# A change to a kernel

A Trainium2 kernel in Tile for eight cores. Each change is traced through the code before it is run; then its result is given, and at the end why.

## The inputs

From the reference program:

~~~python
kernel_name = 'mk_seq_postln_d1_jaxref_r8_1ad984'
~~~

The reference program's inputs, by name, type and shape, before any split over the cores:

~~~text
L0_attn_x: bfloat16 [8, 512, 256]
L0_attn_Wq: bfloat16 [256, 256]
L0_attn_Wk: bfloat16 [64, 256]
L0_attn_Wv: bfloat16 [64, 256]
L0_attn_Wo: bfloat16 [256, 256]
L0_ffn_w_gate: bfloat16 [256, 1024]
L0_ffn_w_up: bfloat16 [256, 1024]
L0_ffn_w_down: bfloat16 [1024, 256]
~~~

## The kernel

This version passes the check below.

~~~python
import numpy as np
import ml_dtypes
import concourse.bass as bass
import concourse.tile as tile
from concourse import mybir
BF = mybir.dt.bfloat16
F32 = mybir.dt.float32
A = mybir.AluOpType
F = mybir.ActivationFunctionType
SCALE = 8.0 ** -0.5
EPS = 1e-5
S, D, H, G = 512, 256, 32, 8
SETS = [(0, 0), (0, 1), (0, 2), (1, 0), (1, 1), (1, 2), (2, 0), (2, 1)]
BLOCKS = [(0, 128), (128, 128), (256, 128), (384, 64), (448, 64)]
def input_shard_spec():
    return {"L0_attn_x": (("core_a", "core_b", "hbm"), None, None)}
def _consts():
    ident = np.eye(128, dtype=np.float32)
    pq = np.zeros((128, 256), np.float32)
    for i in range(3):
        for r in range(4):
            for d in range(8):
                rho, col = 32 * i + 8 * r + d, 32 * r + 8 * i + d
                pq[rho, col] = 1.0
                e, sgn = (d - 4, 1.0) if d >= 4 else (d + 4, -1.0)
                pq[32 * i + 8 * r + e, 128 + col] = sgn
    pkv = np.zeros((128, 192), np.float32)
    for g in range(G):
        for d in range(8):
            c = 8 * g + d
            pkv[c, c] = 1.0
            e, sgn = (d - 4, 1.0) if d >= 4 else (d + 4, -1.0)
            pkv[8 * g + e, 64 + c] = sgn
            pkv[64 + c, 128 + c] = 1.0
    sel = np.zeros((128, 8, 128), np.float32)
    ones = np.zeros((128, 24), np.float32)
    par_of = (np.arange(128) // 32) % 2
    ones[:, 16] = par_of == 0
    ones[:, 17] = par_of == 1
    for s, (t, i) in enumerate(SETS):
        for r in range(4):
            for d in range(8):
                sel[8 * s + d, s, 32 * r + 8 * i + d] = 1.0
                sel[64 + 8 * s + d, s, 32 * r + 8 * i + d] = 1.0
            ones[32 * r + 24 + i, 2 * s + r % 2] = 1.0
            ones[32 * r + 27 + i, 2 * s + r % 2] = 1.0
    inv = 1.0 / 10000.0 ** (np.arange(0, 8, 2, dtype=np.float32) / 8)
    fr = np.einsum("i,j->ij", np.arange(S, dtype=np.float32), inv.astype(np.float32))
    emb = np.concatenate([fr, fr], -1)
    cos = np.tile(np.cos(emb).T, (16, 1))
    sin = np.tile(np.sin(emb).T, (16, 1))
    kcs = np.concatenate([cos[:64], sin[64:]], 0)
    return ident, pq, pkv, ones, cos, sin, kcs, sel
def kernel(tc, ins, outs):
    nc = tc.nc
    out = outs[0]
    x = ins["L0_attn_x"]
    ident, pq, pkv, ones, cos, sin, kcs, sel = _consts()
    bf = ml_dtypes.bfloat16
    cat = lambda *ps: np.ascontiguousarray(np.concatenate(ps, 1))
    c_a = nc.inline_tensor(cat(ident, pkv).astype(bf), name="c_a")
    c_b = nc.inline_tensor(cat(kcs).astype(bf), name="c_b")
    c_c = nc.inline_tensor(cat(pq, cos[:, :128], sin[:, :128], sel[:, 0, :]).astype(bf), name="c_c")
    c_d = nc.inline_tensor(cat(cos[:, 128:], sin[:, 128:]).astype(bf), name="c_d")
    c_e = nc.inline_tensor(np.ascontiguousarray(sel[:, 1:].reshape(128, 896)).astype(bf), name="c_e")
    c_f = nc.inline_tensor(np.ascontiguousarray(ones), name="c_f")
    import contextlib
    with contextlib.ExitStack() as es:
        cp = es.enter_context(tc.tile_pool(name="const", bufs=1))
        wp = es.enter_context(tc.tile_pool(name="work", bufs=2))
        pp = es.enter_context(tc.tile_pool(name="probs", bufs=4))
        psS = es.enter_context(tc.tile_pool(name="psS", bufs=2, space=bass.MemoryType.PSUM))
        psM = es.enter_context(tc.tile_pool(name="psM", bufs=4, space=bass.MemoryType.PSUM))
        ms = contextlib.ExitStack()
        ms.enter_context(tc.manual_schedule(engines={mybir.EngineType.PE, mybir.EngineType.Activation, mybir.EngineType.DVE, mybir.EngineType.Pool}))
        ca = cp.tile([128, 320], BF, name="ca")
        kcst = cp.tile([128, S], BF, name="kcst")
        cc_ = cp.tile([128, 640], BF, name="cc_")
        trig = cp.tile([128, 2, 384], BF, name="trig")
        selt = cp.tile([128, 7, 128], BF, name="selt")
        onesf = cp.tile([128, 24], F32, name="onesf")
        xs = cp.tile([128, 4, D], BF, name="xs")
        wq = cp.tile([96, 3, D], BF, name="wq")
        wkv = cp.tile([128, D], BF, name="wkv")
        wo = cp.tile([128, 2, D], BF, name="wo")
        wg = cp.tile([128, 2, 1024], BF, name="wg")
        wu = cp.tile([128, 2, 1024], BF, name="wu")
        wd = cp.tile([128, 2, 4, D], BF, name="wd")
        xv = x[0, :, :].rearrange("(t p) d -> p t d", p=128)
        nc.scalar.dma_start(out=ca[:], in_=c_a[:, :])
        nc.sync.dma_start(out=wkv[:64, :], in_=ins["L0_attn_Wk"][:, :])
        nc.sync.dma_start(out=wkv[64:, :], in_=ins["L0_attn_Wv"][:, :])
        nc.scalar.dma_start(out=xs[:, 0:2, :], in_=xv[:, 0:2, :])
        nc.sync.dma_start(out=xs[:, 2:4, :], in_=xv[:, 2:4, :])
        nc.scalar.dma_start(out=kcst[:], in_=c_b[:, :])
        nc.sync.dma_start(out=wq[:, 0:2, :], in_=ins["L0_attn_Wq"][0:192, :].rearrange("(t p) d -> p t d", p=96))
        nc.sync.dma_start(out=cc_[:], in_=c_c[:, :])
        nc.sync.dma_start(out=onesf[:], in_=c_f[:, :])
        nc.sync.dma_start(out=wq[:64, 2, :], in_=ins["L0_attn_Wq"][192:256, :])
        nc.sync.dma_start(out=selt[:], in_=c_e[:, :].rearrange("p (a s) -> p a s", a=7))
        nc.sync.dma_start(out=trig[:], in_=c_d[:, :].rearrange("p (a s) -> p a s", a=2))
        nc.sync.dma_start(out=wo[:], in_=ins["L0_attn_Wo"][:, :].rearrange("(t p) d -> p t d", p=128))
        nc.sync.dma_start(out=wg[:], in_=ins["L0_ffn_w_gate"][:, :].rearrange("(t p) i -> p t i", p=128))
        nc.sync.dma_start(out=wu[:], in_=ins["L0_ffn_w_up"][:, :].rearrange("(t p) i -> p t i", p=128))
        nc.sync.dma_start(out=wd[:], in_=ins["L0_ffn_w_down"][:, :].rearrange("(h j r) n -> j h r n", h=2, r=4))
        idt = ca[:, 0:128]
        pkvt = ca[:, 128:320]
        pqt = cc_[:, 0:256]
        trig0 = cc_[:, 256:512].rearrange("p (a s) -> p a s", a=2)
        sel0 = cc_[:, 512:640]
        zero = cp.tile([128, 512], BF, name="zero")
        nc.vector.memset(zero[:], 0.0)
        mhalf = cp.tile([128, 1], F32, name="mhalf")
        nc.gpsimd.memset(mhalf[:], -0.5)
        id2 = cp.tile([128, 128], BF, name="id2")
        nc.gpsimd.tensor_scalar(id2[:], idt, 2.0, None, op0=A.mult)
        xT = cp.tile([128, 2, S], BF, name="xT")
        wqT = cp.tile([128, 3, 2, 256], BF, name="wqT")
        wkvT = cp.tile([128, 2, 192], BF, name="wkvT")
        woT = cp.tile([128, 2, D], BF, name="woT")
        QT = cp.tile([128, 3, S], BF, name="QT")
        KR = cp.tile([128, S], BF, name="KR")
        KF = cp.tile([128, 8, S], BF, name="KF")
        KP = [[cp.tile([128, S], BF, name="KP%d_%d" % (i, j)) for j in range(2)] for i in range(8)]
        V = cp.tile([128, 4, G, 9], BF, name="V")
        nc.gpsimd.memset(V[:, :, :, 8:9], 1.0)
        work = [0.0]
        def mm(o_, l_, r_, start, stop):
            nc.tensor.matmul(o_, l_, r_, start=start, stop=stop)
            n = 1
            for k in r_.shape[1:]:
                n *= k
            work[0] += n * l_.shape[0] / 128.0
        def tr(o_, i_, id_):
            nc.tensor.transpose(o_, i_, id_)
            work[0] += i_.shape[1] * i_.shape[0] / 128.0
        def warm(dst, n):
            nc.tensor.matmul(dst, zero[:, 0:128], zero[:, 0:n], start=True, stop=True)
            work[0] += n
        du = psM.tile([128, 512], F32, name="du", tag="om")
        for _ in range(6):
            warm(du[:], 512)
        pkw = psM.tile([128, 2, 192], F32, name="pkw", tag="om")
        for kt in range(2):
            mm(pkw[:, kt, :], wkv[:, kt * 128:(kt + 1) * 128], pkvt, True, True)
        nc.vector.tensor_copy(wkvT[:], pkw[:])
        pt = [psM.tile([128, 2, 256], BF, name="ptx", tag="om") for _ in range(2)]
        for hf in range(2):
            for tt in range(2):
                for kt in range(2):
                    tr(pt[hf][:, kt, tt * 128:(tt + 1) * 128], xs[:, 2 * hf + tt, kt * 128:(kt + 1) * 128], idt)
        nc.vector.tensor_copy(xT[:, :, 0:256], pt[0][:])
        nc.scalar.copy(xT[:, :, 256:512], pt[1][:])
        scA = psS.tile([128, 1024], F32, name="sc", tag="sc")
        scB = psS.tile([128, 1024], F32, name="sc", tag="sc")
        def wq_t(t, dst):
            n = 96 if t < 2 else 64
            for kt in range(2):
                mm(dst[:, kt * 256:(kt + 1) * 256], wq[:n, t, kt * 128:(kt + 1) * 128], pqt[:n, :], True, True)
        def q_mm(t, c0, cn, da, dr):
            for o_, lo in ((da, 0), (dr, 128)):
                for kt in range(2):
                    mm(o_, wqT[:, t, kt, lo:lo + 128], xT[:, kt, c0:c0 + cn], kt == 0, kt == 1)
        def q_rope(dst, pa, pr, shape, cos_, sin_):
            ta = wp.tile([128, 384], BF, name="ta")
            tb = wp.tile([128, 384], BF, name="tb")
            n = 1
            for k in shape:
                n *= k
            va, vb = ta[:, 0:n], tb[:, 0:n]
            if len(shape) == 2:
                va, vb = (v.rearrange("p (t q) -> p t q", t=shape[0]) for v in (va, vb))
            nc.vector.tensor_tensor(va, pa, cos_, op=A.mult)
            nc.vector.tensor_tensor(vb, pr, sin_, op=A.mult)
            nc.vector.tensor_tensor(dst, va, vb, op=A.add)
        pka = psM.tile([128, 512], F32, name="pka", tag="om")
        for hf in range(2):
            for kt in range(2):
                mm(pka[:, hf * 256:(hf + 1) * 256], wkvT[:, kt, 0:128], xT[:, kt, hf * 256:(hf + 1) * 256], kt == 0, kt == 1)
        for hf in range(2):
            cs = slice(hf * 256, (hf + 1) * 256)
            nc.vector.tensor_tensor(KR[:, cs], pka[:, cs], kcst[:, cs], op=A.mult)
        wq_t(0, scA[:, 0:512])
        nc.scalar.copy(wqT[:, 0].rearrange("p k c -> p (k c)"), scA[:, 0:512])
        wq_t(1, scA[:, 512:1024])
        nc.scalar.copy(wqT[:, 1].rearrange("p k c -> p (k c)"), scA[:, 512:1024])
        pk = psM.tile([128, 512], F32, name="pk", tag="om")
        mm(pk[:], sel0, KR[:], True, True)
        q_mm(0, 0, 128, scB[:, 0:128], scB[:, 128:256])
        wq_t(2, scB[:, 512:1024])
        nc.scalar.activation(KP[0][0][:], pk[:], F.Identity, scale=onesf[:, 16:17], bias=onesf[:, 0:1])
        q_rope(QT[:, 0, 0:128], scB[:, 0:128], scB[:, 128:256], (128,), trig0[:, 0, :], trig0[:, 1, :])
        nc.scalar.copy(wqT[:, 2].rearrange("p k c -> p (k c)"), scB[:, 512:1024])
        nc.vector.tensor_scalar(KP[0][1][:], pk[:], onesf[:, 17:18], onesf[:, 1:2], op0=A.mult, op1=A.add)
        def setup_rest():
            def kp_set(s, tag, engs):
                pk = psM.tile([128, 512], F32, name="pk", tag="om")
                mm(pk[:], selt[:, s - 1, :], KR[:], True, True)
                nc.vector.tensor_copy(KF[:, s, :], pk[:])
                for par in range(2):
                    engs[par].tensor_scalar(KP[s][par][:], KF[:, s, :], onesf[:, 16 + par:17 + par], onesf[:, 2 * s + par:2 * s + par + 1], op0=A.mult, op1=A.add)
            kp_set(1, "u", (nc.vector, nc.vector))
            pv = psM.tile([128, 4, 64], F32, name="pv", tag="om")
            for kt in range(4):
                for k2 in range(2):
                    mm(pv[:, kt, :], xT[:, k2, kt * 128:(kt + 1) * 128], wkvT[:, k2, 128:192], k2 == 0, k2 == 1)
            nc.vector.tensor_copy(V[:, :, :, 0:8], pv[:].rearrange("p k (g d) -> p k g d", g=G))
            yield
            kp_set(2, "om", (nc.vector, nc.gpsimd))
            yield
            kp_set(3, "om", (nc.gpsimd, nc.gpsimd))
            yield
            pa = psM.tile([128, 2, 128], F32, name="pa", tag="om")
            pr = psM.tile([128, 2, 128], F32, name="pr", tag="om")
            for t in (1, 2):
                q_mm(t, 0, 128, pa[:, t - 1, :], pr[:, t - 1, :])
            q_rope(QT[:, 1:3, 0:128], pa[:], pr[:], (2, 128), *(trig0[:, k:k + 1, :].to_broadcast([128, 2, 128]) for k in range(2)))
            yield
            tag = ["g", "u"]
            for step in (4, 5, "q0", 6, "q1", 7, "q2"):
                if isinstance(step, int):
                    kp_set(step, "om", (nc.gpsimd, nc.gpsimd))
                else:
                    t = int(step[1])
                    pa = psM.tile([128, 384], F32, name="pa", tag="om")
                    pr = psM.tile([128, 384], F32, name="pr", tag="om")
                    for o_, lo in ((pa, 0), (pr, 128)):
                        for kt in range(2):
                            mm(o_[:], wqT[:, t, kt, lo:lo + 128], xT[:, kt, 128:512], kt == 0, kt == 1)
                        if lo == 0:
                            yield
                    q_rope(QT[:, t, 128:512], pa[:], pr[:], (384,), trig[:, 0, :], trig[:, 1, :])
                yield
            woP = cp.tile([128, 2, 2, 128], BF, name="woP")
            for ot in range(2):
                nc.gpsimd.tensor_copy(woP[:, ot].rearrange("p j (h d) -> p j h d", d=8), wo[:, ot, :].rearrange("p (h j d) -> p j h d", j=2, d=8))
            yield
            pt = psM.tile([128, 2, D], BF, name="pto", tag="om")
            for kt in range(2):
                for ot in range(2):
                    tr(pt[:, kt, ot * 128:(ot + 1) * 128], woP[:, ot, kt, :], idt)
            nc.vector.tensor_copy(woT[:], pt[:])
        def scores_exp(b0, bn, heads, pad):
            sc = psS.tile([128, 1024], F32, name="sc", tag="sc")
            if pad > 0:
                warm(sc[:, 0:pad], pad)
            scv = sc[:].rearrange("p (b k j q) -> p b k j q", b=2, k=4, q=bn)
            for kt in range(4):
                for j in range(len(heads) // 2):
                    for b in range(2):
                        s, r = divmod(heads[j], 4)
                        p = 64 * b
                        mm(scv[:, b, kt, j, :], KP[s][r][p:p + 64, kt * 128:(kt + 1) * 128],
                           QT[p:p + 64, SETS[s][0], b0:b0 + bn], True, True)
            pr = pp.tile([128, 1024], BF, name="pr")
            nc.scalar.activation(pr[:], sc[:], F.Exp, scale=SCALE)
            return pr[:].rearrange("p (b k n) -> p b k n", b=2, k=4)
        def av(o, pr, heads, bn):
            for b in range(2):
                h = heads[0] + 2 * b
                for kt in range(4):
                    mm(o[:, h if bn == 128 else h // 2, :], pr[:, b, kt, :], V[:, kt, h // 4, :], kt == 0, kt == 3)
        def layernorm(dst, y, bn, eps):
            st = wp.tile([128, 6], F32, name="st")
            mv = wp.tile([128, 2], F32, name="mv")
            ve = wp.tile([128, 1], F32, name="ve")
            rs = wp.tile([128, 1], F32, name="rs")
            nc.vector.bn_stats(st[:bn, :], y)
            nc.vector.bn_aggr(mv[:bn, :], st[:bn, :])
            nc.vector.tensor_scalar(ve[:bn, :], mv[:bn, 1:2], eps, None, op0=A.add)
            nc.gpsimd.tensor_tensor(rs[:bn, :], ve[:bn, :], mhalf[:bn, :], op=A.pow)
            nc.vector.tensor_scalar(dst, y, mv[:bn, 0:1], rs[:bn, :], op0=A.subtract, op1=A.mult)
        ffn_done = [0]
        tail = [False]
        def post(bi, o):
            b0, bn = BLOCKS[bi]
            last = bi == len(BLOCKS) - 1
            def gap(n=1):
                for _ in range(n):
                    yield
            nh = H if bn == 128 else H // 2
            rd = wp.tile([128, H], F32, name="rd")
            on = wp.tile([128, 256], BF, name="on")
            nc.vector.reciprocal(rd[:, :nh], o[:, :, 8])
            if bn == 128:
                onv = on[:].rearrange("p (j h d) -> p h j d", j=2, d=8)
                ov = o[:].rearrange("p (h j) e -> p h j e", j=2)[:, :, :, 0:8]
                rv = rd[:].rearrange("p (h j) -> p h j", j=2).unsqueeze(3).to_broadcast([128, 16, 2, 8])
            else:
                onv = on[:, 0:128].rearrange("p (h d) -> p h d", d=8)
                ov = o[:, :, 0:8]
                rv = rd[:, :nh].unsqueeze(2).to_broadcast([128, nh, 8])
            nc.vector.tensor_tensor(onv, ov, rv, op=A.mult)
            yield from gap(3 if bn == 128 else 2)
            pt = psM.tile([128, 2, 128], BF, name="pt2", tag="om")
            if bn == 128:
                for j in range(2):
                    tr(pt[:, j, :], on[:, j * 128:(j + 1) * 128], idt)
            else:
                tr(pt[:, :, 0:64], on[:, 0:128], idt)
            oT = wp.tile([128, 2, 128], BF, name="oT")
            nc.vector.tensor_copy(oT[:, :, :bn], pt[:, :, :bn])
            yield from gap()
            pw = psM.tile([128, D], F32, name="pwo", tag="om")
            for kt in range(2):
                mm(pw[:bn, kt * 128:(kt + 1) * 128], xT[:, kt, b0:b0 + bn], idt, kt == 0, False)
            for kt in range(2):
                mm(pw[:bn, :], oT[:, kt, :bn], woT[:, kt, :], False, kt == 1)
            x1 = wp.tile([128, D], BF, name="x1", bufs=3)
            layernorm(x1[:bn, :], pw[:bn, :], bn, EPS)
            yield from gap(3)
            pt = psM.tile([128, 2, 128], BF, name="pt3", tag="om")
            for kt in range(2):
                tr(pt[:, kt, :bn], x1[:bn, kt * 128:(kt + 1) * 128], idt[:bn, :bn])
            x1T = wp.tile([128, 2, 128], BF, name="x1T")
            nc.vector.tensor_copy(x1T[:, :, :bn], pt[:, :, :bn])
            yield from gap()
            hs = []
            def up_half(pool_tile, w, hf, r0):
                for r in (r0, r0 + 1):
                    for kt in range(2):
                        mm(pool_tile[:, r, :bn], w[:, kt, bass.ds(hf * 512 + r, 128, step=4)], x1T[:, kt, :bn], kt == 0, kt == 1)
            while ffn_done[0] < bi:
                yield
            for hf in range(2):
                if last:
                    gu = psS.tile([128, 2, 4, 128], F32, name="gu", tag="sc")
                    pg, pu = gu[:, 0], gu[:, 1]
                else:
                    pg = psM.tile([128, 4, 128], F32, name="pg", tag="om")
                up_half(pg, wg, hf, 0)
                yield from gap()
                up_half(pg, wg, hf, 2)
                yield from gap()
                th = wp.tile([128, 4, 128], F32, name="th")
                silu = tail[0]
                if silu:
                    nc.scalar.activation(th[:, :, :bn], pg[:, :, :bn], F.Silu)
                else:
                    nc.scalar.activation(th[:, :, :bn], pg[:, :, :bn], F.Tanh, scale=0.5)
                if not last:
                    pu = psM.tile([128, 4, 128], F32, name="pu", tag="om")
                up_half(pu, wu, hf, 0)
                yield from gap()
                up_half(pu, wu, hf, 2)
                h = wp.tile([128, 4, 128], F32, name="h")
                a = wp.tile([128, 4, 128], F32, name="a")
                if silu:
                    nc.vector.scalar_tensor_tensor(h[:, :, :bn], th[:, :, :bn], 2.0, pu[:, :, :bn], op0=A.mult, op1=A.mult)
                    nc.scalar.activation(a[:, :, :bn], h[:, :, :bn], F.Abs)
                else:
                    g1 = wp.tile([128, 4, 128], F32, name="g1")
                    nc.vector.scalar_tensor_tensor(g1[:, :, :bn], th[:, :, :bn], 1.0, pg[:, :, :bn], op0=A.add, op1=A.mult)
                    nc.vector.tensor_tensor(h[:, :, :bn], g1[:, :, :bn], pu[:, :, :bn], op=A.mult)
                    nc.vector.tensor_scalar(a[:, :, :bn].bitcast(mybir.dt.int32), h[:, :, :bn].bitcast(mybir.dt.int32), 0x7FFFFFFF, None, op0=A.bitwise_and)
                mx = wp.tile([128, 2, 128], F32, name="mx")
                mn = wp.tile([128, 2, 128], F32, name="mn")
                av_ = a[:].rearrange("p (u v) q -> p u v q", v=2)
                nc.vector.tensor_tensor(mx[:, :, :bn], av_[:, :, 0, :bn], av_[:, :, 1, :bn], op=A.max)
                nc.vector.tensor_tensor(mn[:, :, :bn], av_[:, :, 0, :bn], av_[:, :, 1, :bn], op=A.min)
                lo = wp.tile([128, 128], F32, name="lo")
                hi = wp.tile([128, 128], F32, name="hi")
                th2 = wp.tile([128, 128], F32, name="th2")
                nc.vector.tensor_tensor(lo[:, :bn], mx[:, 0, :bn], mx[:, 1, :bn], op=A.min)
                nc.vector.tensor_tensor(hi[:, :bn], mn[:, 0, :bn], mn[:, 1, :bn], op=A.max)
                nc.vector.tensor_tensor(th2[:, :bn], lo[:, :bn], hi[:, :bn], op=A.max)
                mk = wp.tile([128, 4, 128], BF, name="mk")
                nc.vector.tensor_tensor(mk[:, :, :bn], a[:, :, :bn], th2[:, :bn].unsqueeze(1).to_broadcast([128, 4, bn]), op=A.is_ge)
                hh = wp.tile([128, 4, 128], BF, name="hh", tag="hh", bufs=3)
                (nc.vector if last and hf else nc.gpsimd).tensor_tensor(hh[:, :, :bn], mk[:, :, :bn], h[:, :, :bn], op=A.mult)
                hs.append(hh)
            ffn_done[0] += 1
            yield from gap(2)
            pd = psM.tile([128, D], F32, name="pd", tag="om")
            for kt in range(2):
                mm(pd[:bn, kt * 128:(kt + 1) * 128], x1T[:, kt, :bn], id2[:], kt == 0, False)
            for hf in range(2):
                for r in range(4):
                    mm(pd[:bn, :], hs[hf][:, r, :bn], wd[:, hf, r, :], False, hf == 1 and r == 3)
                if hf == 0:
                    yield from gap(4)
            ob = wp.tile([bn, D], BF, name="ob", tag="ob%d" % bi, bufs=1)
            every = cp.tile([bn, 8, D], BF, name="every%d" % bi)
            layernorm(ob[:bn, :], pd[:bn, :], bn, 4 * EPS)
            with tc.collective(replica_groups=[list(range(8))], shared_outs=[every[:]], sems=1) as cc:
                (recv,) = cc.sems
                cc.remote_dma_broadcast_einops(every[:], ob[:], remote_sem=recv, repeat="R p f -> S p R f")
                cc.wait_inc(recv, 16, acquire=[every[:]])
            nc.sync.dma_start(out=out[:, b0:b0 + bn, :].rearrange("r p f -> p r f"), in_=every[:bn])
            yield
        chunks = []
        for bi, (b0, bn) in enumerate(BLOCKS):
            if bn == 128:
                hl = [[4 * s + par, 4 * s + par + 2] for s in range(8) for par in range(2)]
            else:
                hl = [[4 * s + r for r in range(4)] for s in range(8)]
            for heads in hl:
                chunks.append((bi, b0, bn, heads, heads is hl[-1]))
        LAG = 2
        os_, prs = {}, {}
        active = [setup_rest()]
        def advance():
            for g in reversed(list(active)):
                if next(g, "end") == "end":
                    active.remove(g)
        def do_av(c):
            bi, b0, bn, heads, last = chunks[c]
            if bi not in os_:
                os_[bi] = psM.tile([128, H if bn == 128 else H // 2, 9], F32, name="o", tag="om")
            av(os_[bi], prs.pop(c), heads, bn)
            if last:
                active.append(post(bi, os_[bi]))
        for c, (bi, b0, bn, heads, last) in enumerate(chunks):
            pad = 0 if c == 0 else int(min(512, max(0, 950 - work[0])))
            work[0] = -pad
            prs[c] = scores_exp(b0, bn, heads, pad)
            if c >= LAG:
                do_av(c - LAG)
            advance()
        for c in range(len(chunks) - LAG, len(chunks)):
            do_av(c)
        ms.close()
        tail[0] = True
        while active:
            for g in reversed(list(active)):
                with tc.high_priority() if g is active[-1] else contextlib.nullcontext():
                    if next(g, "end") == "end":
                        active.remove(g)
~~~

## The check

Each version is built for the chip and then run in the instruction-level simulator with its race detector on. The run must end, and the outputs must be finite and agree with the reference within bounds. A version can fail by a data race, a semaphore race, a deadlock, NaN or inf, wrong values, a read of memory that it has not written, or a refusal by the build. The simulator fills memory that was never written with NaN and refuses most reads of bytes that still belong to an earlier tile. Tile gives a tile its slot at its first write; tiles of one tag take their slots in the order in which the code first writes them, while other ready work may be reordered; a deadlock over slots is found when the kernel is built.

## Change 1, to the kernel above

~~~diff
--- before.py
+++ after.py
@@ -329,7 +329,7 @@
                 else:
                     pg = psM.tile([128, 4, 128], F32, name="pg", tag="om")
                 up_half(pg, wg, hf, 0)
-                yield from gap()
+                yield from gap(int(bn == 128))
                 up_half(pg, wg, hf, 2)
                 yield from gap()
                 th = wp.tile([128, 4, 128], F32, name="th")
@@ -341,7 +341,7 @@
                 if not last:
                     pu = psM.tile([128, 4, 128], F32, name="pu", tag="om")
                 up_half(pu, wu, hf, 0)
-                yield from gap()
+                yield from gap(int(bn == 128))
                 up_half(pu, wu, hf, 2)
                 h = wp.tile([128, 4, 128], F32, name="h")
                 a = wp.tile([128, 4, 128], F32, name="a")
@@ -370,7 +370,7 @@
                 (nc.vector if last and hf else nc.gpsimd).tensor_tensor(hh[:, :, :bn], mk[:, :, :bn], h[:, :, :bn], op=A.mult)
                 hs.append(hh)
             ffn_done[0] += 1
-            yield from gap(2)
+            yield from gap(2 if bn == 128 else 1)
             pd = psM.tile([128, D], F32, name="pd", tag="om")
             for kt in range(2):
                 mm(pd[:bn, kt * 128:(kt + 1) * 128], x1T[:, kt, :bn], id2[:], kt == 0, False)
@@ -378,7 +378,7 @@
                 for r in range(4):
                     mm(pd[:bn, :], hs[hf][:, r, :bn], wd[:, hf, r, :], False, hf == 1 and r == 3)
                 if hf == 0:
-                    yield from gap(4)
+                    yield from gap(4 if bn == 128 else 3)
             ob = wp.tile([bn, D], BF, name="ob", tag="ob%d" % bi, bufs=1)
             every = cp.tile([bn, 8, D], BF, name="every%d" % bi)
             layernorm(ob[:bn, :], pd[:bn, :], bn, 4 * EPS)
~~~

### Trace

1. Hunks in order.
 - First: the yield between the two `up_half(pg, ...)` calls becomes `gap(int(bn == 128))`. It touches `pg` (psM tag "om", or `gu` in tag "sc" for the last block).
 - Second: the same for the two `up_half(pu, ...)` calls.
 - Third: the gap after `ffn_done[0] += 1` goes from 2 to 1 for bn 64. This moves `pd` ("om") and the reads of `hh` (3 slots).
 - Fourth: the gap between the halves of `pd` goes from 4 to 3 for bn 64. This moves `ob`, `every` and the collective.

2. Which blocks change? `int(bn == 128)` is 1 for blocks 0 to 2, with 2 and 4 in the other hunks, so these keep their yields. `gap(0)` runs no iteration, and `yield from` returns at once. Only blocks 3 and 4 differ.

3. Are the changed yields inside the manual schedule? Chunks are 16+16+16+8+8 = 64. With LAG 2, block 3's last av (chunk 55) runs at c=57, so post(3) is advanced at c=57..63, seven times. Its yields before the FFN are 2+1+3+1 = 7, all unchanged. Post(4) is appended by the trailing `do_av(63)`. Every changed yield therefore falls after `ms.close()`, and engine order in the main part is untouched.

4. State at the tail. Post(2) starts at c=49 and has 15 advances; its yields before `ffn_done` number 3+1+3+1+6 = 14, so the 15th sets `ffn_done` to 3. The order per round is post4, post3, post2.
 - Post2: R1 yields; R2 `pd` and half 0; R6 half 1 and collective.
 - Post3: R1 passes `while ffn_done[0] < bi` (3) and writes all of `pg`; R2 `th`, `pu`, first `hh`, second `pg`; R3 second `hh`, `ffn_done` = 4; R4 `pd`; R7 finish.
 - Post4: R1 divides `o`; R3 `pt2`; R4 `pwo`; R7 `pt3` and `x1T`; R8 passes the wait with 4; R8 and R9 use `gu`; R11 `pd`; R14 finish.

5. Do the four "om" slots run out, giving a deadlock? R1: `o` of block 4 is last read by post4's first segment, before post3's `pg`. R2: `pg`, then `pu`; the Silu path reads `pg` only in `th`, and `pu` ends at `h`; the second `pg` and post2's `pd` leave 2 live. R3: `pt2` comes and goes, then `pu`, for at most 3 live. R4: `pwo` beside post2's `pd`, then post3's `pd`. R7: `pt3` beside post3's `pd`. No point in code order needs a fifth.

6. Can `hh`, with bufs=3, wedge now that post3 is quicker? At R2 post3 writes its first `hh` before post2's `pd` in that round: post2's two plus this one make 3. At R3 the fourth tile takes the slot of post2's first `hh`, last read by `mm(pd..., hs[hf]...)` in R2 of post2, earlier in code. That matmul needs only an "om" slot, available by step 5. Post4's first `hh` comes at R9, after post2's second was read at R6. This closes, with no tile to spare at R3.

7. `x1T` has 2 slots. Post4 writes its tile at R7; post2's ended with the `id2` matmuls at R2, and post3's at R4. `th`, `h`, `a`, `mx`, `mk` of post3 now live within one segment; post4's begin at R9.

8. "sc": each `gu` is 4 KiB, two banks. The two tiles at R8 and R9 follow the last exp reads. `pg` and `pu` occupy one 2 KiB bank each, so the Tanh or Silu read of one does not share a bank with the `pu` writes.

9. Do closer matmuls break accumulation? The Trainium skill's PSUM page says a first-in-group write clears the bits of the whole bank. In `up_half` each r runs kt 0 then 1 before the next r, so a later clear hits only finished columns. `pd` starts once, and its second 128 columns overwrite on cleared bits. No other tile enters its bank during the gap.

10. Collectives: issue order was post2 R6, post3 later, post4 last; now R6, R7, R14. The order stays 2, 3, 4 on every core, with separate `ob%d` and `every%d` tiles, and `acquire=[every[:]]` precedes the output DMA. How `tc.collective` assigns `sems=1` is not shown; each call takes its own through `cc.sems`.

11. Forecast: a pass. The riskiest access is post3's second `hh` at R3, closed by post2's half-0 `mm(pd[:bn, :], hs[hf][:, r, :bn], ...)` at R2. Residual doubt lies in scheduling of the two nearby collectives.

Verdict before the run: it passes the check (chance of passing: 91 in 100).

### Result

The version passed the check.

## Why change 1 passed

A near version deadlocked:

~~~text
concourse.bass_interp.DeadlockException: Deadlock detected!
Tile pt2_2139 (needed by I-2140, InstMatmult from kernel.py::135) is waiting for a slot of tag 'om' of pool 'psM' (bufs=4); all of that tag's slots are held by o_2095, pd_2069, pg_2028, pu_2106.
If the tiles on a line above must be live at the same time, raise bufs= for their tag or give some of them another tag.
Core 0, ins I-2142, InstTensorCopy from kernel.py::302 deadlocked waiting for instruction I-2140, InstMatmult from kernel.py::135 to complete in instruction I-2142
Core 0, ins I-2143, InstMatmult from kernel.py::129 deadlocked waiting for instruction I-2140, InstMatmult from kernel.py::135 to start in instruction I-2143
[cut]
~~~

From that version to this one:

~~~diff
--- before.py
+++ after.py
@@ -12,5 +12,5 @@
 S, D, H, G = 512, 256, 32, 8
 SETS = [(0, 0), (0, 1), (0, 2), (1, 0), (1, 1), (1, 2), (2, 0), (2, 1)]
-BLOCKS = [(0, 128), (128, 64), (192, 128), (320, 64), (384, 64), (448, 64)]
+BLOCKS = [(0, 128), (128, 128), (256, 128), (384, 64), (448, 64)]
 def input_shard_spec():
     return {"L0_attn_x": (("core_a", "core_b", "hbm"), None, None)}
@@ -330,5 +330,5 @@
                     pg = psM.tile([128, 4, 128], F32, name="pg", tag="om")
                 up_half(pg, wg, hf, 0)
-                yield from gap()
+                yield from gap(int(bn == 128))
                 up_half(pg, wg, hf, 2)
                 yield from gap()
@@ -342,5 +342,5 @@
                     pu = psM.tile([128, 4, 128], F32, name="pu", tag="om")
                 up_half(pu, wu, hf, 0)
-                yield from gap()
+                yield from gap(int(bn == 128))
                 up_half(pu, wu, hf, 2)
                 h = wp.tile([128, 4, 128], F32, name="h")
@@ -371,5 +371,5 @@
                 hs.append(hh)
             ffn_done[0] += 1
-            yield from gap(2)
+            yield from gap(2 if bn == 128 else 1)
             pd = psM.tile([128, D], F32, name="pd", tag="om")
             for kt in range(2):
@@ -379,5 +379,5 @@
                     mm(pd[:bn, :], hs[hf][:, r, :bn], wd[:, hf, r, :], False, hf == 1 and r == 3)
                 if hf == 0:
-                    yield from gap(4)
+                    yield from gap(4 if bn == 128 else 3)
             ob = wp.tile([bn, D], BF, name="ob", tag="ob%d" % bi, bufs=1)
             every = cp.tile([bn, 8, D], BF, name="every%d" % bi)
~~~

The scarcest resource is the four "om" slots under a fixed PE order. The near version shows how they run out.

There, recounted from its `BLOCKS`, the fifth block's post asks for `pt2` at c=59. The next block's `o` began at c=58. The third block's `pd` began at c=57 and is held by `yield from gap(4)`. The fourth block's `pg` began at c=56, and its `pu` was half written at c=58. This matches the order of pg_2028, pd_2069, o_2095, pu_2106, pt2_2139. `reversed(list(active))` places `pt2` before the second `up_half(pu, wu, hf, 2)`, so `pu` cannot be freed. The rule comes from the message: all slots of the tag are held.

Here the third block ends at chunk 47, so post2's `pd` comes in R2, after `ms.close()` and after the last `o` is read. At c=59 `pt2` meets only `o` and `pg`. That `BLOCKS` line is also in the kernel before the change, and it protected that kernel.

The changed gaps act only in the tail. There post3 writes both halves of `pu` in one segment, and at most three "om" tiles overlap in code order. On the near `BLOCKS`, the new gaps would by count also finish that `pu` before c=59; not run.

On a chip. No chip run of this version is shown, and a pass in the simulator leaves that open.

The trace in hindsight. Steps 3 and 5 decided it: post3 is advanced seven times at c=57 to c=63 and spends its 7 unchanged yields there, so every shortened gap lies in the tail, and the slot count there stays at three or fewer. Step 6 recounts correctly: the fourth `hh` reuses the slot of post2's first, read in R2, and the fifth comes at R9, after the second was read in R6. Step 10 rested partly on unprinted `tc.collective` code; the pass settles, for the simulator, that the nearer collectives at R6 and R7 do no harm. Step 5 counted only the tail; in the loop, unchanged, c=60 holds `o`, `pg`, `pu` and `pwo`, all four slots.

To carry over. When yields between interleaved generators or block sizes change, list per round which tiles of a shared PSUM tag are live, in the order of the fixed PE queue, and check that none waits for a slot that only a later instruction frees.
